# A change to a kernel

A Trainium2 kernel in Tile. Each change is traced through the code before it is run; then its result is given, and at the end why.

## The inputs

From the reference program:

~~~python
kernel_name = 'mk_sandwich_d1_jaxref_r4_75e187'
~~~

The reference program's inputs, by name, type and shape:

~~~text
L0_attn_hidden_states: float32 [8, 512, 1024]
L0_attn_Wq: float32 [1024, 1024]
L0_attn_Wk: float32 [1024, 1024]
L0_attn_Wv: float32 [1024, 1024]
L0_attn_Wo: float32 [1024, 1024]
L0_ffn_weight: float32 [1024, 1024]
L0_ffn_bias: float32 [1024]
L0_ffn_lora_A: float32 [3, 16, 1024]
L0_ffn_lora_B: float32 [3, 1024, 16]
L0_ffn_lora_start_indices: int32 [4]
~~~

## The kernel

This version passes the check below. Parts that the changes do not touch are left out, as marked.

~~~python
from collections import defaultdict
from contextlib import ExitStack
import concourse.bass as bass
import concourse.tile as tile
from concourse import mybir
from concourse.bass import ts
from concourse.masks import make_identity
from concourse._compat import with_exitstack
F32 = mybir.dt.float32
I32 = mybir.dt.int32
AF = mybir.ActivationFunctionType
ALU = mybir.AluOpType
PSUM = bass.MemoryType.PSUM
DRAM = bass.MemoryType.DRAM
P = 128
B, S, E = 8, 512, 1024
HEADS, HD = 16, 64
NT = S // P
NK = E // P
NH = NK // 2
HT = S // 2
NG = 2
HALF = 512
# ... lines 24 to 27 left out
ALL = slice(None)
PRODUCTS = [
    ("L11", "R11", "a"),
    ("S2", "T2", "b"),
    ("S1", "T1", "c"),
    ("S3", "T3", "b"),
    ("L12", "R21", "a"),
    ("L22", "T4", "d"),
    ("S4", "R22", "c"),
]
NP = len(PRODUCTS)
GROUPS = {
    "P1": ("L11", "R11", "A"),
    "P2": ("L12", "R21", "c11"),
    "P3": ("S4", "R22", "A"),
    "P4": ("L22", "T4", "c21"),
    "P5": ("S1", "T1", "c22"),
    "P6": ("S2", "T2", "U"),
    "P7": ("S3", "T3", "c12"),
# ... lines 47 to 49 left out
SUB = 256
SUBS = {
    "P1": ("L11", "R11", "a"),
    "P2": ("L12", "R21", "a"),
    "P3": ("S4", "R22", "c"),
    "P4": ("L22", "T4", "d"),
    "P5": ("S1", "T1", "c"),
    "P6": ("S2", "T2", "b"),
    "P7": ("S3", "T3", "b"),
}
SLOTS = ["P6", "P1", "P3", "P5", "P4", "P7", "P2"]
QK = {"P1": "A", "P2": "B", "P6": "D", "P7": "E", "P4": "F", "P5": "D", "P3": "E"}
ACCS = {"a": 1, "b": 2, "c": 2, "d": 1}
SLOT_L = {"L11": 0, "L12": 1, "S3": 2, "L22": 3, "S1": 4, "S2": 5, "S4": 6}
SLOT_R = {"R11": 0, "R21": 1, "T3": 2, "R22": 3, "T1": 4, "T2": 5, "T4": 6}
# ... lines 65 to 70 left out
class Product:
# ... lines 72 to 84 left out
    def drain(self, n):
# ... lines 86 to 89 left out
        elif n == 2:
            add(self._tmp("u2"), t["p1"], "b")
        elif n == 4:
            add(t["p1"], t["p1"], "b")
            add(self.dest(1, 1), t["p1"], "c")
        elif n == 5:
            nc.scalar.copy(self.dest(0, 0), acc["a"])
        elif n == 6:
            add(self.dest(1, 0), t["p1"], "d")
        elif n == 7:
            add(self.dest(0, 1), t["u2"], "c")
@with_exitstack
def sandwich_kernel(
# ... lines 103 to 105 left out
    wqk: bass.AP,
    wv: bass.AP,
    wo: bass.AP,
    wf: bass.AP,
    lora_a: bass.AP,
    lora_b: bass.AP,
    bias: bass.AP,
    starts: bass.AP,
    rope: bass.AP,
    lora_idx: bass.AP,
    out: bass.AP,
):
    nc = tc.nc
    ctx.enter_context(tc.manual_schedule())
    const = ctx.enter_context(tc.tile_pool(name="const", bufs=1))
    dram = ctx.enter_context(tc.tile_pool(name="dram", bufs=1, space=DRAM))
    ident = const.tile([P, P], F32, name="ident")
    make_identity(nc, ident)
    eps = const.tile([P, 1], F32, name="eps")
    nc.gpsimd.memset(eps, EPS)
    eps_sd = const.tile([P, 1], F32, name="eps_sd")
    attn = [dram.tile([P, NG, 2, 7, 2, P], F32, name=f"attn_{b}") for b in range(B)]
    x1d = [dram.tile([P, NT, E], F32, name=f"x1_{b}") for b in range(B)]
    x1t = [dram.tile([P, NT, NK, P], F32, name=f"x1t_{b}") for b in range(B)]
# ... lines 130 to 136 stand in the diff
        got = []
        for e in evs:
            if isinstance(e, tuple) and e[0] == "pe":
                got.append(e[1]())
        if filler:
            filler()
        got = iter(got)
        for e in evs:
            if not isinstance(e, tuple):
                e()
            elif e[0] == "post":
                e[1](next(got))
    def at(tick, fn, kind=None):
        events[tick].append((kind, fn) if kind else fn)
    def run_rest():
        for k in sorted(events):
            run(k, None)
        assert not events, sorted(events)
    N2 = len(GROUPS) * NP
    env = {}
    LW = {"wv": {}, "wo": {}, "wf": {}}
    RX = {}
# ... lines 159 to 184 stand in the diff
        g, h = int(n[1]) - 1, int(n[2]) - 1
        open_right(pool, q, n)
        if q < B:
            nc.sync.dma_start(out=RX[q, n], in_=attn[q][:, g, h])
            return
        src = x1t[q - B]
        nc.sync.dma_start(
            out=RX[q, n][:, 0:4].rearrange("p (t k) c n -> p t (k c n)", t=2),
            in_=src[:, 2 * h : 2 * h + 2, ts(g, NH), :].rearrange("p t k n -> p t (k n)"),
        )
    def sub_right(q, n, eng):
        t = RX[q, n]
        for out, x, y in SUM_R:
            eng.tensor_tensor(t[:, out], t[:, x], t[:, y], op=ALU.subtract)
    def sum_right(pool, q, n, eng, part=slice(0, 3)):
        x, y = {"T1": ("R12", "R11"), "T2": ("R22", "T1"), "T4": ("R21", "T2"), "T3": ("R22", "R12")}[n]
        if (q, n) in RX:
            pass
        elif n == "T3":
            RX[q, n] = RX[q, "R12"]
        else:
            open_right(pool, q, n)
        for c in (slice(0, 2), slice(2, 4), slice(4, 7))[part]:
            eng.tensor_tensor(RX[q, n][:, c], RX[q, x][:, c], RX[q, y][:, c], op=ALU.subtract)
    def next_roles():
        old = dict(role)
        for new, was in (("R11", "R11"), ("R21", "R21"), ("R12", "T4"), ("R22", "T1"),
                         ("T1", "R12"), ("T2", "T2"), ("T4", "R22")):
# ... lines 213 to 217 left out
    class Group:
        def __init__(self, q, g):
            self.q, self.name = q, f"{q}_{g}"
            self.L, self.R, self.tag = GROUPS[g]
            self.W = LW["wv" if q < 0 else "wo" if q < B else "wf"]
            self.lora = LORA.get(g) if q >= B else None
            self.acc, self.t, self.opened = {}, {}, False
        def product(self, p):
            l, r, a = SUBS[p]
            first = a not in self.acc
            if first:
                self.acc[a] = env["acc"].tile(
                    [P, SUB], F32, tag=a, bufs=ACCS[a], name=f"acc{a}_{self.name}"
                )
            acc = self.acc[a]
            left, right = self.W[self.L], RX[self.q, self.R]
            for k in range(2):
                nc.tensor.matmul(
                    acc, lhsT=right[:, SLOT_R[r], k, :], rhs=left[:, SLOT_L[l], k, :],
                    start=(first and k == 0), stop=True, skip_group_check=True,
                )
            if self.lora and p in LORA_SUB:
                half, cols = self.lora
                i, c = LORA_SUB[p]
                nc.tensor.matmul(
                    acc, lhsT=hts[self.q - B][:, cols[c], :],
                    rhs=env["lb"][:, half * HALF + i * SUB : half * HALF + (i + 1) * SUB],
                    start=False, stop=True, skip_group_check=True,
                )
        def dest(self, i, j):
# ... lines 248 to 250 left out
            return C[self.q, self.tag][:, j, ts(i, SUB)]
        def drain(self, p):
            acc, t = self.acc, self.t
            add = lambda out, x, a: nc.vector.tensor_tensor(out, acc[a], x, op=ALU.add)
            if p == "P1":
                for n, k in (("p1", 1), ("u2", 2)):
                    t[n] = env["tmp"].tile([P, SUB], F32, tag=n, bufs=k, name=f"{n}_{self.name}")
                nc.scalar.copy(t["p1"], acc["a"])
                add(t["u2"], t["p1"], "b")
            elif p == "P7":
# ... lines 261 to 263 left out
            elif p == "P2":
                nc.scalar.copy(self.dest(0, 0), acc["a"])
            elif p == "P3":
                add(self.dest(0, 1), t["u2"], "c")
    def combine(q, out, x, y, eng):
        for j in (ALL,) if eng is nc.vector else (0, 1):
            eng.tensor_tensor(C[q, out][:, j], C[q, x][:, j], C[q, y][:, j], op=ALU.add)
    COMBINE = (
        (18, nc.vector, "c11", "c11", "A"), (38, nc.gpsimd, "c21", "c21", "c12"),
        (45, nc.vector, "U", "U", "A"), (46, nc.vector, "c22", "c22", "U"),
        (47, nc.gpsimd, "c21", "c21", "U"), (48, nc.vector, "c12", "c12", "c22"),
        (52, nc.vector, "c22", "c22", "A"),
    )
    def products(q0, count, order):
        cur, before, todo = None, None, None
        def fill(q, g, p):
            nonlocal cur, before, todo
# ... lines 281 to 287 left out
            if todo:
                todo[0].drain(todo[1])
            todo = (group, name) if group else None
        for n in range(count * N2 + 4):
            q, m = divmod(n, N2)
            g, p = divmod(m, NP)
            run(n, lambda q=q, g=g, p=p: fill(q0 + q, g, p))
    ln = {}
    def stats(key, srcs, step):
        small = env["small"]
        if step == 0:
            ln[key] = small.tile([P, 2, 6], F32, tag="bnst", name=f"bn_{key}")
        if step < 2:
            nc.vector.bn_stats(ln[key][:, step, :], srcs[step])
        if step == 1:
# ... lines 303 to 305 left out
        if step == 2:
# ... lines 307 to 310 left out
        if step == 3:
# ... lines 312 to 317 left out
    def norm(key, dst, src):
        rs, nb = ln[key]
        nc.scalar.activation(dst, src, AF.Identity, bias=nb, scale=rs)
    stay, operands, early, psum = ExitStack(), ExitStack(), ExitStack(), ExitStack()
    right = lambda to, name, bufs=1: to.enter_context(
        tc.tile_pool(name=name, bufs=bufs, side="right")
# ... lines 324 to 327 left out
    gvp, wvp, wvl = (right(operands, name) for name in ("gv", "wv", "wvl"))
    ps_p = env["acc"] = psum.enter_context(tc.tile_pool(name="ps_p0", bufs=1, space=PSUM))
    ps_t = psum.enter_context(tc.tile_pool(name="ps_t0", bufs=2, space=PSUM))
    xp = early.enter_context(tc.tile_pool(name="xp", bufs=4))
    chp = early.enter_context(tc.tile_pool(name="ch0", bufs=1))
    xs = {}
    dve, pool = nc.vector, nc.gpsimd
    def load_x(b, t):
        xs[b, t] = xp.tile([P, E], F32, tag="x", name=f"x_{b}_{t}")
        nc.sync.dma_start(out=xs[b, t], in_=x[b, ts(t, P), :])
    def stats_x(b, t, step):
        stats(f"v{b}_{t}", [xs[b, t][:, ts(h, HALF)] for h in range(2)], step)
    def norm_x(b, t):
        for h in range(2):
            v = xs[b, t][:, ts(h, HALF)]
            norm(f"v{b}_{t}", v, v)
    def transpose_x(b, t, g):
        pt = ps_t.tile([P, NH, P], F32, tag="tp", name=f"ptx_{b}_{t}_{g}")
        for k in range(NH):
            nc.tensor.transpose(pt[:, k, :], xs[b, t][:, ts(NH * g + k, P)], ident)
        return pt
    def keep_x(b, t, g, pt):
        h, c = divmod(t, 2)
# ... lines 351 to 356 left out
    def store_operand(b, n):
        m = SLOT_R[n]
        nc.sync.dma_start(out=xop[b // 2][:, 7 * m : 7 * m + 7, b % 2], in_=RX[b - B, n])
    def store_v(b, tag, half, h):
        nc.sync.dma_start(out=vd[b][:, 2 * h : 2 * h + 2, ts(half, HALF)], in_=C[b - B, tag])
    def plan_x(b, base):
# ... lines 363 to 373 left out
                at(base + k + c, lambda t=t, g=g: transpose_x(b, t, g), "pe")
                at(base + k + c, lambda pt, t=t, g=g: keep_x(b, t, g, pt), "post")
            at(base + k + 3, lambda n=n: sub_right(b - B, n, pool))
        for n, k in (("T1", 38), ("T2", 45), ("T4", 52), ("T3", 63)):
            eng = dve if n in ("T1", "T3") else pool
            for m in range(3):
                at(
                    base + k + (m if eng is dve else 0),
                    lambda n=n, m=m, eng=eng: sum_right(gvp, b - B, n, eng, slice(m, m + 1)),
                )
        for n, k in (
            ("R11", 18), ("R21", 25), ("R22", 40), ("T1", 44), ("T2", 54), ("T4", 60), ("T3", 69)
        ):
            at(base + k, lambda n=n: store_operand(b, n))
    def prepare(t):
        for m in range(4):
            stats_x(0, t, m)
        norm_x(0, t)
    tags = {"L11": "L11", "L12": "L12", "L22": "L22", "L21": "S3"}
    nc.scalar.activation(eps_sd, eps, AF.Sqrt)
    for n in (0, 1, "L11", 2, 3, "L12", "L22", "L21"):
# ... lines 395 to 414 stand in the diff
            at(3 + 2 * g + t - 2, lambda pt, t=t, g=g: keep_x(0, t, g, pt), "post")
    for k, n in ((5, "R12"), (7, "R22")):
        at(k, lambda n=n: sub_right(-B, n, dve))
    for k, n in ((6, "T1"), (8, "T2"), (9, "T4"), (21, "T3")):
        for m in range(3):
# ... lines 420 to 429 stand in the diff
        base = b * N2
        if b + 1 < B:
            plan_x(b + 1, base)
        for k, *op in COMBINE:
# ... lines 434 to 446 stand in the diff
            else:
# ... lines 448 to 465 stand in the diff
    phase_a, streams, work2 = ExitStack(), ExitStack(), {}
    def start_ring():
        early.close()
        work2["ring"] = streams.enter_context(tc.tile_pool(name="ring", bufs=9))
        for n in range(8):
            load_slot(n)
    slots = {}
    def load_slot(n):
        if n >= UQ * N2:
            return
        u, m = divmod(n, N2)
        g, bp = divmod(u, B // 2)
        l, r, _ = GROUPS[list(QK)[m // NP]]
# ... lines 479 to 485 stand in the diff
            slots[n].append(t)
    CU = {}
    def open_cu(u, tag):
        CU[u, tag] = cq.tile([P, 2, 2, 2, 2, P], F32, tag=tag, name=f"{tag}_q{u}")
    def quad_group(u, m):
        n0 = u * N2 + m * NP
        def mm(acc, p, first):
            ls, xs_ = slots.pop(n0 + p)
            for w in range(2):
                for k in range(2):
                    nc.tensor.matmul(
                        acc[:, :, w, :], lhsT=ls[:, k, w, :], rhs=xs_[:, :, k, :],
                        start=(first and w == 0 and k == 0), stop=True, skip_group_check=True,
                    )
        name = list(QK)[m]
        opened = []
        def dest(i, j):
            if not opened:
                opened.append(1)
                open_cu(u, QK[name])
            return CU[u, QK[name]][:, i, j]
        return Product(nc, ps_p, pw, [P, 2, 2, P], f"q{u}_{name}", mm, dest)
    def add_cu(u, out, x, i, eng):
        o, x = CU[u, out][:, i], CU[u, x][:, i]
        eng.tensor_tensor(o, o, x, op=ALU.add)
    qk = {}
    def rotate(u, j, q, step, m={}):
        e, o = (CU[u, n][:, q] for n in (("B", "F"), ("E", "D"))[j])
# ... lines 514 to 518 left out
        if step == 0:
            for i in range(2):
                m[i] = pw.tile([P, 2, 4, P], F32, tag=f"m{i}", name=f"m{i}_{u}_{j}_{q}")
            nc.vector.tensor_tensor(m[0], ov, tab[1], op=ALU.mult)
            nc.vector.tensor_tensor(m[1], ev, tab[1], op=ALU.mult)
        elif step == 1:
            nc.vector.tensor_tensor(ev, ev, tab[0], op=ALU.mult)
            nc.vector.tensor_tensor(ov, ov, tab[0], op=ALU.mult)
        elif step == 2:
            nc.gpsimd.tensor_tensor(ev, ev, m[0], op=ALU.add)
            nc.gpsimd.tensor_tensor(ov, ov, m[1], op=ALU.add)
        else:
            for h in range(4):
                i = 2 * q + h // 2
                if (u, i) not in qk:
                    qk[u, i] = work2["qk"].tile([P, NT, 2, 2, P], F32, tag="qk", name=f"qk_{u}_{i}")
                for c, v in ((0, e), (1, o)):
                    r = (h % 2) * HD + c * 32
                    nc.sync.dma_start(
                        out=qk[u, i][r : r + 32, 2 * j : 2 * j + 2], in_=v[h * 32 : (h + 1) * 32]
                    )
    def plan_unit(u, base):
# ... lines 541 to 547 stand in the diff
        for j, q, ticks in (
# ... lines 549 to 555 stand in the diff
    ops = {}
    class Pair:
        def __init__(self, u, n):
            self.u = u
            self.i, self.s = divmod(n, 2)
            self.g, bp = divmod(u, B // 2)
            self.b = 2 * bp + self.s
            self.name = f"{u}_{n}"
            self.pr, self.sm, self.ps = {}, {}, {}
        def load(self):
            self.v = work2["v"].tile([P, NT, P], F32, tag="v", name=f"v_{self.name}")
            nc.sync.dma_start(out=self.v, in_=vd[self.b][:, :, ts(NH * self.g + self.i, P)])
        def scores(self, qbs):
            qT, kT = (qk[self.u, self.i][:, :, self.s, w] for w in range(2))
            ps = ps_s.tile([P, 2, S], F32, tag="s", name=f"s_{self.name}_{qbs[0]}")
            at = 0
            for qb in qbs:
                L = (qb + 1) * P
                for j in range(2):
                    r = slice(j * HD, (j + 1) * HD)
                    nc.tensor.matmul(
                        ps[:, j, at : at + L],
# ... lines 578 to 615 left out
        def transpose(self, qbs):
            if qbs[0] == 0:
                self.pT = [
                    work2["work"].tile([P, NT, S], F32, tag="pT", name=f"pT_{self.name}_{j}")
                    for j in range(2)
                ]
            self.pt = []
            for j in range(2):
                pt = ps_t.tile([P, NT, P], F32, tag="tp", name=f"ptp_{self.name}_{qbs[0]}_{j}")
                n = 0
                for qb in qbs:
                    for kb in range(qb + 1):
                        nc.tensor.transpose(pt[:, n, :], self.pr[qb][:, j, ts(kb, P)], ident)
                        n += 1
                self.pt.append(pt)
        def keep(self, qbs):
            for j in range(2):
# ... lines 633 to 636 left out
                else:
                    (qb,) = qbs
                    copy(self.pT[j][:, : qb + 1, ts(qb, P)], self.pt[j][:, : qb + 1, :])
        def values(self):
            self.po = po = ps_v.tile([P, S], F32, tag="v", name=f"po_{self.name}")
            for kb in range(NT):
                for j in range(2):
                    nc.tensor.matmul(
                        po[j * HD : (j + 1) * HD, kb * P :],
                        lhsT=self.v[:, kb, ts(j, HD)],
                        rhs=self.pT[j][:, kb, kb * P :],
                        start=(kb == 0),
                        stop=(kb == NT - 1),
                    )
        def store(self):
            key = self.b, self.g
            if key not in ops:
                ops[key] = work2["ops"].tile([P, 2, 7, 2, P], F32, tag="ops", name=f"ops_{self.b}_{self.g}")
            kq, i = divmod(self.i, 2)
            nc.vector.tensor_copy(
                ops[key][:, :, kq : kq + 3 : 2, i, :],
                self.po[:, :].rearrange("p (h t n) -> p h t n", h=2, t=2),
            )
        def sum(self, step):
            t = ops[self.b, self.g]
            if step < 4:
                out, x, y = SUM_R[step]
                nc.gpsimd.tensor_tensor(t[:, :, out], t[:, :, x], t[:, :, y], op=ALU.subtract)
            else:
                nc.sync.dma_start(out=attn[self.b][:, self.g], in_=t)
        def plan(self, base, last):
            A, B2, C3 = (0, 1), (2,), (3,)
            at(base, lambda: self.scores(A), "pe")
# ... lines 670 to 676 stand in the diff
                at(base + k - 2, lambda qbs=qbs: self.scale(qbs))
                at(base + k, lambda qbs=qbs: self.transpose(qbs), "pe")
                at(base + k, lambda _, qbs=qbs: self.keep(qbs), "post")
            at(base + last, self.values, "pe")
            at(base + last, lambda _: self.store(), "post")
            if self.i == NH - 1:
                for m, k in enumerate((14, 15, 16, 17, 19)):
                    at(base + k, lambda m=m: self.sum(m))
    products(-B, B, lambda q: ORDER)
    psum.close()
    operands.close()
    late = {k - (B * N2 + 4): events[k] for k in sorted(events)}
    events.clear()
    events.update(late)
    cq, pw, trig, chp = (
        streams.enter_context(tc.tile_pool(name=name, bufs=1)) for name in ("cq", "pw", "trig", "ch")
    )
    ps_p = phase_a.enter_context(tc.tile_pool(name="ps_p", bufs=3, space=PSUM))
    ps_s = phase_a.enter_context(tc.tile_pool(name="ps_s", bufs=1, space=PSUM))
    ps_t = phase_a.enter_context(tc.tile_pool(name="ps_t", bufs=2, space=PSUM))
    ps_v = phase_a.enter_context(tc.tile_pool(name="ps_v", bufs=1, space=PSUM))
    cos = trig.tile([P, S], F32, name="cos")
# ... lines 699 to 711 left out
            out=mask[:, S - P :], in_=mask[:, S - P :], compare_op=ALU.is_ge, fill=MASK_VAL,
            base=0, pattern=[[-1, P]], channel_multiplier=1,
        )
        select_adapters(ac)
    def select_adapters(ac):
        nc.sync.dma_start(out=idx_sb, in_=lora_idx)
        st_i = ac.tile([P, 4], I32, name="st_i")
        nc.sync.dma_start(out=st_i, in_=starts.to_broadcast([P, 4]))
        st_f = ac.tile([P, 4], F32, name="st_f")
        nc.vector.tensor_copy(st_f, st_i)
        le = ac.tile([P, 4, B], F32, name="le")
        for n in range(4):
            nc.vector.tensor_scalar(
                le[:, n, :], idx_sb[:, 2:], st_f[:, n : n + 1], None, op0=ALU.is_ge
            )
        low = ac.tile([P, B], F32, name="low")
        nc.vector.tensor_scalar(low, le[:, 0, :], -1.0, 2.0, op0=ALU.mult, op1=ALU.add)
        nc.vector.tensor_tensor(low, low, le[:, 1, :], op=ALU.mult)
        nc.vector.tensor_tensor(low, low, le[:, 0, :], op=ALU.add)
        nc.vector.tensor_scalar(sel, le[:, 3, :], 3.0, None, op0=ALU.add)
        nc.vector.tensor_tensor(sel, sel, low, op=ALU.subtract)
        nc.vector.tensor_tensor(sel, sel, le[:, 2, :], op=ALU.mult)
# ... lines 734 to 742 stand in the diff
        u, m = divmod(n, N2)
        m, p = divmod(m, NP)
        if p == 0:
            before, cur = cur, quad_group(u, m)
        cur.product(p)
        if p:
            cur.drain(p)
        elif before:
            before.drain(NP)
        load_slot(n + 8)
    for u in range(UQ + 1):
# ... lines 754 to 765 stand in the diff
        else:
            run(base, lambda: cur.drain(NP))
            for k in range(base + 1, base + 4):
                run(k, None)
# ... lines 770 to 791 stand in the diff
        wop2 = a.enter_context(tc.tile_pool(name="w2b", bufs=1, side="right"))
        cp = a.enter_context(tc.tile_pool(name="cp", bufs=1, side="right"))
        lc = a.enter_context(tc.tile_pool(name="lc", bufs=1, side="right"))
        rows = a.enter_context(tc.tile_pool(name="rows", bufs=3, side="right"))
        small = a.enter_context(tc.tile_pool(name="small2", bufs=3, side="right"))
        tmp = a.enter_context(tc.tile_pool(name="tmp2", bufs=1, side="right"))
        ps_p = a.enter_context(tc.tile_pool(name="ps_p2", bufs=1, space=PSUM))
        ps_t = a.enter_context(tc.tile_pool(name="ps_t2", bufs=2, space=PSUM))
        env.update(acc=ps_p, cp=cp, tmp=tmp, small=small, cbufs=2)
        la_sb = lc.tile([P, NK, HD], F32, name="la_sb")
        nc.gpsimd.memset(la_sb, 0.0)
        nc.sync.dma_start(out=la_sb[:, :, 0:NR], in_=lora_a.rearrange("(k p) r -> p k r", p=P))
        lb_sb = lc.tile([P, E], F32, name="lb_sb")
        nc.gpsimd.memset(lb_sb, 0.0)
        env["lb"] = lb_sb
        nc.sync.dma_start(out=lb_sb[0:NR, :], in_=lora_b)
        nc.sync.dma_start(out=lb_sb[HD : HD + NR, :], in_=lora_b)
        nc.sync.dma_start(out=lb_sb[NR : NR + 1, :], in_=bias)
        NQ = 2 * B
        hto = {}
        def load_ht(b):
            t = hts[b] = lc.tile([P, 9, P], F32, tag="htb", name=f"htb_{b}")
# ... lines 814 to 818 left out
        def halves(q, t):
            h, j = divmod(t, 2)
# ... lines 821 to 823 left out
        def load_row(q, t):
            row[q, t] = rows.tile([P, E], F32, tag="row", name=f"row_{q}_{t}")
            src = x[q, ts(t, P), :] if q < B else x1d[q - B][:, t, :]
            nc.sync.dma_start(out=row[q, t], in_=src)
        def add_row(q, t, h):
            c = halves(q, t)[h]
            nc.gpsimd.tensor_tensor(c, c, row[q, t][:, ts(h, HALF)], op=ALU.add)
        def store_rows(q, t):
            for h, c in enumerate(halves(q, t)):
                dst = x1d[q][:, t, ts(h, HALF)] if q < B else out[q - B, ts(t, P), ts(h, HALF)]
                nc.sync.dma_start(out=dst, in_=c)
        xT = {}
        def transpose_x1(q, t, g):
# ... lines 837 to 839 left out
            for k in range(NH):
                nc.tensor.transpose(pt[:, k, :], row[q, t][:, ts(NH * g + k, P)], ident)
            return pt
        def keep_x1(q, t, g, pt):
            nc.scalar.copy(xT[q, t // 2][:, t % 2, ts(g, NH), :], pt)
# ... lines 845 to 850 left out
                    start=(k < 2), stop=(k >= NK - 2),
                )
            return ph
        def lora_keep(q, h, ph):
            ht = hto[q, h] = lc.tile([P, 2 * P], F32, tag="ht", name=f"ht_{q}_{h}")
            nc.vector.tensor_scalar(
                ht, ph[:, 0:2, :], sel[:, q : q + 1], idx_sb[:, 1:2], op0=ALU.mult, op1=ALU.add
            )
        def store_x1(q, h):
            nc.sync.dma_start(out=htd[q][:, h * 2 * P : (h + 1) * 2 * P], in_=hto[q, h])
            nc.sync.dma_start(out=x1t[q][:, 2 * h : 2 * h + 2], in_=xT[q, h])
        def plan_right(q, base):
            at(base + 6, next_roles)
            for n, k in (("R11", 10), ("R21", 17), ("R12", 24), ("R22", 31)):
                at(base + k, lambda n=n: load_right(gp, q, n))
                if q >= B:
                    at(base + k + 4, lambda n=n: sub_right(q, n, nc.gpsimd))
            for n, k in (("T1", 38), ("T2", 45), ("T4", 52), ("T3", 63)):
                eng = nc.vector if q >= B and n in ("T1", "T3") else nc.gpsimd
                for m in range(3):
                    at(
                        base + k + (m if eng is nc.vector else 0),
# ... lines 873 to 901 stand in the diff
                key = f"{'o' if q < B else 'y'}{q}_{t}"
                at(k + 2, lambda t=t: load_row(q, t))
                for m in range(4):
                    at(k + m, lambda t=t, m=m, key=key: stats(key, halves(q, t), m))
                for h in range(2):
                    at(k + 4 + h, lambda t=t, h=h, key=key: norm(key, halves(q, t)[h], halves(q, t)[h]))
                    at(k + 6 + h, lambda t=t, h=h: add_row(q, t, h))
                at(k + 12, lambda t=t: store_rows(q, t))
                if q < B:
                    key = f"x{q}_{t}"
                    for m in range(4):
                        at(k + 12 + m, lambda t=t, m=m, key=key: stats(key, halves(q, t), m))
                    for h in range(2):
                        at(k + 16 + h, lambda t=t, h=h, key=key: norm(
                            key, row[q, t][:, ts(h, HALF)], halves(q, t)[h]
                        ))
                    for g in range(2):
                        at(k + 20 + g, lambda t=t, g=g: transpose_x1(q, t, g), "pe")
                        at(k + 20 + g, lambda pt, t=t, g=g: keep_x1(q, t, g, pt), "post")
                    if t % 2:
                        at(k + 23, lambda t=t: lora_in(q, t // 2), "pe")
                        at(k + 23, lambda ph, t=t: lora_keep(q, t // 2, ph), "post")
                        at(k + 26, lambda t=t: store_x1(q, t // 2))
        def plan_last(q, base):
# ... lines 926 to 934 left out
                sd = small.tile([P, 1], F32, tag="sd", name=f"sd_{key}")
                nc.scalar.activation(sd, mv[:, 1:2], AF.Sqrt, bias=eps, scale=1.0)
                ln[key] = mv, sd
            def end(t, h, eng):
                key = f"y{q}_{t}"
                c = halves(q, t)[h]
                norm(key, c, c)
                eng.tensor_tensor(c, c, row[q, t][:, ts(h, HALF)], op=ALU.add)
                nc.sync.dma_start(out=out[q - B, ts(t, P), ts(h, HALF)], in_=c)
            def sum_c12(j):
                nc.vector.tensor_tensor(
                    C[q, "c12"][:, j, :], C[q, "A"][:, j, :], C[q, "U"][:, j, :], op=ALU.add
                )
            dve, pool = nc.vector, nc.gpsimd
            for t in range(3):
                at(base + 34, lambda t=t: load_row(q, t))
            for t in range(2):
                at(base + 46 + t, lambda t=t: [ready(t, 0), ready(t, 1), moments_of(t)])
                at(base + 47 + t, lambda t=t: [stats(f"y{q}_{t}", None, 3), end(t, 0, pool), end(t, 1, pool)])
            at(base + 48, lambda: [load_row(q, 3), ready(2, 1)])
            at(base + 49, lambda: [sum_c12(0), ready(2, 0), moments_of(2), ready(3, 1)])
# ... lines 956 to 968 stand in the diff
                plan_right(q + 1, base)
            if q >= B - 1 and q + 1 < NQ:
                k = 10 if q == B - 1 else 52
                at(base + k, lambda q=q: load_ht(q + 1 - B))
                at(base + k + (6 if q == B - 1 else 1), lambda q=q: sub_ht(q + 1 - B))
            if q == B - 1:
                plan_left(base)
            dve, pool = nc.vector, nc.gpsimd
            for k, e, res, l, r in (
                (18, dve, "c11", "c11", "A"), (38, pool, "c21", "c21", "c12"), (45, dve, "U", "U", "A"),
                (46, dve, "c22", "c22", "U"), (47, pool, "c21", "c21", "U"),
                (48, dve, "c12", "c12", "c22"), (52, dve, "c22", "c22", "A"),
            ) if q + 1 < NQ else (
                (18, dve, "U", "U", "A"), (31, dve, "c12", "c12", "U"), (33, dve, "U", "U", "c22"),
                (34, pool, "c22", "c22", "c12"), (39, pool, "c11", "c11", "A"),
                (45, dve, "c21", "c21", "c12"),
            ):
                at(base + k, lambda a=(q, res, l, r, e): combine(*a))
            if q + 1 < NQ:
                plan_rows(q, base)
            else:
                plan_last(q, base)
        products(0, NQ, lambda q: ORDER if q + 1 < NQ else LAST)
        run_rest()
    gp.release()
    wop.release()
_OUTS = [((B, S, E), "float32")]
def _shape_constants():
    import numpy as np
    inv_freq = np.float32(1.0) / np.power(
        np.float32(10000.0), np.arange(0, HD, 2, dtype=np.float32) / np.float32(HD)
    )
    ang = np.arange(S, dtype=np.float32)[:, None] * inv_freq[None, :]
    rope = np.stack([np.tile(np.cos(ang).T, (4, 1)), np.tile(np.sin(ang).T, (4, 1))])
    idx = np.zeros((P, B + 2), np.float32)
    idx[:, 0] = -1
    for r in (0, HD):
        idx[r : r + NR, 0] = np.arange(NR) // RANK + 2
    idx[NR, 1] = 1
    idx[:, 2:] = np.arange(B)[None, :]
    return rope.astype(np.float32), idx
def kernel(
    L0_attn_hidden_states,
    L0_attn_Wq,
    L0_attn_Wk,
    L0_attn_Wv,
    L0_attn_Wo,
    L0_ffn_weight,
    L0_ffn_bias,
    L0_ffn_lora_A,
    L0_ffn_lora_B,
    L0_ffn_lora_start_indices,
):
    import numpy as np
    import concourse.bacc as bacc
    from concourse.bass_utils import run_bass_kernel_spmd
    def by_octets(w):
        w = np.asarray(w).reshape(2, 2, 2, P, NG, 2, 4, HD // 2, 2)
        w = w.transpose(4, 2, 3, 8, 0, 5, 1, 6, 7).reshape(NG, 2, P, 4, 4, 2, 64)
        return w.transpose(0, 1, 5, 2, 3, 4, 6)
# ... lines 1029 to 1041 stand in the diff
        "starts": np.asarray(L0_ffn_lora_start_indices).reshape(1, 4),
        "rope": rope,
        "lora_idx": idx,
    }
    nc = bacc.Bacc("TRN2", target_bir_lowering=False, num_devices=1, dynamic_dma_scratch_size=1024)
    arrays, args = {}, []
    for name, a in given.items():
        a = np.ascontiguousarray(a)
        arrays[f"in_{name}_dram"] = a
        args.append(
            nc.dram_tensor(
                f"in_{name}_dram", a.shape, mybir.dt.from_np(a.dtype), kind="ExternalInput"
            ).ap()
        )
    for i, (shape, dtype) in enumerate(_OUTS):
        args.append(
            nc.dram_tensor(
                f"out_{i}_dram", shape, mybir.dt.from_np(np.dtype(dtype)), kind="ExternalOutput"
            ).ap()
        )
    with tile.TileContext(nc) as tc:
        sandwich_kernel(tc, *args)
    r = run_bass_kernel_spmd(nc, [arrays], core_ids=[0])
    return r.results[0]["out_0_dram"]
~~~

## The check

Each version is built for the chip and then run in the instruction-level simulator with its race detector on. The run must end, and the outputs must be finite and agree with the reference within bounds. A version can fail by a data race, a semaphore race, a deadlock, NaN or inf, wrong values, a read of memory that it has not written, or a refusal by the build. The simulator fills memory that was never written with NaN and refuses most reads of bytes that still belong to an earlier tile. Tile gives a tile its slot at its first write; tiles of one tag take their slots in the order in which the code first writes them, while other ready work may be reordered; a deadlock over slots is found when the kernel is built.

## Change 1, to the kernel above

~~~diff
--- before.py
+++ after.py
@@ -130,7 +130,8 @@
     htd = [dram.tile([P, S], F32, name=f"ht_{b}") for b in range(B)]
     vd = [dram.tile([P, NT, E], F32, name=f"vd_{b}") for b in range(B)]
     xop = [dram.tile([P, 49, 2, 2, P], F32, name=f"xop_{n}") for n in range(B // 2)]
-    wop_d = [dram.tile([P, 49, 2, 2, P], F32, name=f"wqk_{g}") for g in range(NG)]
+    wqk_d = [dram.tile([P, 49, 2, 2, P], F32, name=f"wqk_{g}") for g in range(NG)]
+    w2_d = {n: dram.tile([P, 49, 2, SUB], F32, name=f"{n}_d") for n in ("wo", "wf")}
     events = defaultdict(list)
     def run(tick, filler):
         evs = events.pop(tick, [])
@@ -159,26 +160,27 @@
     C = {}
     hts = {}
     role = {n: i for i, n in enumerate(("R11", "R21", "R12", "R22", "T1", "T2", "T4"))}
-    def load_left(pool, src, name, n, tag):
+    def load_left(pool, src, n, tag):
         i, j = int(n[1]) - 1, int(n[2]) - 1
-        t = LW[name]["S3" if n == "L21" else n] = pool.tile(
-            [P, 7, 2, SUB], F32, tag=tag, name=f"{name}_{n}"
-        )
+        t = LW["wv"]["S3" if n == "L21" else n] = pool.tile([P, 7, 2, SUB], F32, tag=tag, name=f"wv_{n}")
         nc.sync.dma_start(out=t[:, 0:4], in_=src[i, j])
-    def sub_left(name, n, step, eng):
-        t = LW[name][n]
+    def sub_left(n, step, eng):
+        t = LW["wv"][n]
         out, x, y, op = SUM_L[step]
         eng.tensor_tensor(t[:, out], t[:, x], t[:, y], op=op)
-    def sum_left(pool, name, n, tag, part, eng):
-        W = LW[name]
+    def sum_left(pool, n, part, eng):
+        W = LW["wv"]
         x, y, op = {
             "S1": ("S3", "L22", ALU.add), "S3": ("L11", "S3", ALU.subtract),
             "S2": ("S1", "L11", ALU.subtract), "S4": ("L12", "S2", ALU.subtract),
         }[n]
         if n not in W:
-            W[n] = pool.tile([P, 7, 2, SUB], F32, tag=tag, name=f"{name}_{n}")
+            W[n] = pool.tile([P, 7, 2, SUB], F32, tag=n, name=f"wv_{n}")
         c = slice(2 * part, min(2 * part + 2, 7))
         eng.tensor_tensor(W[n][:, c], W[x][:, c], W[y][:, c], op=op)
+    def load_sums(pool, name, n, tag):
+        t = LW[name][n] = pool.tile([P, 7, 2, SUB], F32, tag=tag, name=f"{name}_{n}")
+        nc.sync.dma_start(out=t, in_=w2_d[name][:, 7 * SLOT_L[n] : 7 * SLOT_L[n] + 7])
     def open_right(pool, q, n):
         RX[q, n] = pool.tile([P, 7, 2, P], F32, tag=f"g{role[n]}", name=f"{n}_{q}")
     def load_right(pool, q, n):
@@ -395,20 +397,20 @@
         if isinstance(n, int):
             load_x(0, n)
         else:
-            load_left(wvp if n == "L21" else wvl, wv, "wv", n, tags[n])
+            load_left(wvp if n == "L21" else wvl, wv, n, tags[n])
     for t in range(2):
         prepare(t)
     for g in range(2):
         for t in range(2):
             keep_x(0, t, g, transpose_x(0, t, g))
     for k in range(4):
-        sub_left("wv", "L11", k, dve)
+        sub_left("L11", k, dve)
     sub_right(-B, "R11", dve)
     at(0, lambda: sub_right(-B, "R21", dve))
     for t in (2, 3):
         at(t - 2, lambda t=t: prepare(t))
     for k in range(4):
-        at(2 + k // 2, lambda k=k: sub_left("wv", "L12", k, dve))
+        at(2 + k // 2, lambda k=k: sub_left("L12", k, dve))
     for g in range(2):
         for t in (2, 3):
             at(3 + 2 * g + t - 2, lambda t=t, g=g: transpose_x(0, t, g), "pe")
@@ -420,10 +422,10 @@
             at(k + m // 2, lambda n=n, m=m: sum_right(gvp, -B, n, dve, slice(m, m + 1)))
     for k, n in ((11, "L22"), (13, "S3")):
         for m in range(4):
-            at(k + m // 2, lambda n=n, m=m: sub_left("wv", n, m, dve))
+            at(k + m // 2, lambda n=n, m=m: sub_left(n, m, dve))
     for k, n, eng in ((16, "S1", dve), (24, "S3", dve), (29, "S2", dve), (34, "S4", pool)):
         for m in range(4):
-            at(k + m, lambda n=n, m=m, eng=eng: sum_left(wvp, "wv", n, n, m, eng))
+            at(k + m, lambda n=n, m=m, eng=eng: sum_left(wvp, n, m, eng))
     for n, k in (("R11", 1), ("R21", 4), ("R22", 9), ("T1", 12), ("T2", 13), ("T4", 16), ("T3", 30)):
         at(k, lambda n=n: store_operand(0, n))
     for b in range(B):
@@ -434,13 +436,13 @@
             at(base + k, lambda b=b, op=op: combine(b - B, *op[1:], op[0]))
         for k, tag, half, h in ((22, "c11", 0, 0), (53, "c21", 1, 0), (54, "c12", 1, 1), (57, "c22", 0, 1)):
             at(base + k, lambda b=b, tag=tag, half=half, h=h: store_v(b, tag, half, h))
-    def plan_wqk(chunks, pool, g, n, ticks):
-        k, w, half = n // 4, n // 2 % 2, n % 2
+    def plan_sums(pool, name, src, dst, ticks):
+        cell = {}
         def load():
-            t = chunks[g, n] = pool.tile([P, 7, 7, 64], F32, tag="chunk", name=f"wc_{g}_{n}")
-            nc.sync.dma_start(out=t[:, 0:4, 0:4], in_=wqk[g, k, w, half])
+            t = cell["t"] = pool.tile([P, 7, 7, 64], F32, tag="chunk", name=f"wc_{name}")
+            nc.sync.dma_start(out=t[:, 0:4, 0:4], in_=src)
         def sums(m):
-            t = chunks[g, n]
+            t = cell["t"]
             out, x, y, op = SUM_L[m % 4]
             if m < 4:
                 out, x, y = (t[:, i, 0:4] for i in (out, x, y))
@@ -448,18 +450,24 @@
                 out, x, y = (t[:, :, i] for i in (out, x, y))
             nc.gpsimd.tensor_tensor(out, x, y, op=op)
         def store():
-            nc.sync.dma_start(
-                out=wop_d[g][:, :, k, w, ts(half, 64)],
-                in_=chunks[g, n][:, :, :, :].rearrange("p r s n -> p (r s) n"),
-            )
+            nc.sync.dma_start(out=dst, in_=cell["t"][:, :, :, :].rearrange("p r s n -> p (r s) n"))
         at(ticks[0], load)
         for m in range(8):
-            at(ticks[1] + m * ticks[2], lambda m=m: sums(m))
-        at(ticks[3], store)
-    chunks = {}
+            at(ticks[1] + m, lambda m=m: sums(m))
+        at(ticks[2], store)
+    def plan_part(pool, name, n, ticks):
+        if name in NG_NAMES:
+            g, (k, w, half) = NG_NAMES[name], (n // 4, n // 2 % 2, n % 2)
+            src, dst = wqk[g, k, w, half], wqk_d[g][:, :, k, w, ts(half, 64)]
+        else:
+            k, c = divmod(n, 4)
+            src = {"wo": wo, "wf": wf}[name][k, c]
+            dst = w2_d[name][:, :, k, ts(c, 64)]
+        plan_sums(pool, f"{name}_{n}", src, dst, ticks)
+    NG_NAMES = {"g0": 0, "g1": 1}
     for n, b in enumerate((1, 2, 3, 3, 4, 5, 6, 7)):
         base = b * N2 + (22 if n == 3 else 0)
-        plan_wqk(chunks, chp, 0, n, (base, base + 4, 1, base + 16))
+        plan_part(chp, "g0", n, (base, base + 4, base + 16))
     at((B - 1) * N2 + 34, lambda: start_ring())
     UQ = NG * B // 2
     PAIRS = B
@@ -479,7 +487,7 @@
         sl, sr, _ = PRODUCTS[m % NP]
         slots[n] = []
         for tag, src, i in (
-            ("ls", wop_d[g], 7 * SLOT_L[l] + SLOT_L[sl]), ("xs", xop[bp], 7 * SLOT_R[r] + SLOT_R[sr])
+            ("ls", wqk_d[g], 7 * SLOT_L[l] + SLOT_L[sl]), ("xs", xop[bp], 7 * SLOT_R[r] + SLOT_R[sr])
         ):
             t = work2["ring"].tile([P, 2, 2, P], F32, tag=tag, name=f"{tag}_{n}")
             nc.sync.dma_start(out=t, in_=src[:, i])
@@ -541,7 +549,7 @@
         dve, pool = nc.vector, nc.gpsimd
         for k, eng, out, x in (
             (15, pool, "B", "A"), (22, pool, "A", "D"), (29, pool, "E", "A"), (36, pool, "F", "E"),
-            (43, dve, "A", "D"), (44, dve, "D", "E"), (50, dve, "E", "A"),
+            (43, dve, "A", "D"), (44, dve, "D", "E"), (50 if u + 1 < UQ else 49, dve, "E", "A"),
         ):
             for i in range(2):
                 at(base + k, lambda out=out, x=x, i=i, eng=eng: add_cu(u, out, x, i, eng))
@@ -549,7 +557,7 @@
             (0, 0, (39, 40, 41, 43)), (0, 1, (46, 47, 48, 50)),
         ) + (
             ((1, 0, (51, 52, 53, 55)), (1, 1, (54, 55, 56, 58)))
-            if u + 1 < UQ else ((1, 0, (50,) * 4), (1, 1, (51,) * 4))
+            if u + 1 < UQ else ((1, 0, (49,) * 4), (1, 1, (50,) * 4))
         ):
             for step in range(4):
                 at(base + ticks[step], lambda j=j, q=q, step=step: rotate(u, j, q, step))
@@ -670,7 +678,7 @@
             at(base, lambda _: self.exps(A), "post")
             at(base + 2, lambda: self.scores(B2), "pe")
             at(base + 2, lambda _: self.exps(B2), "post")
-            at(base + 2, self.load)
+            at(base - 4, self.load)
             at(base + 4, lambda: self.scores(C3), "pe")
             at(base + 4, lambda _: self.exps(C3), "post")
             for k, qbs in ((6, A), (8, B2), (10, C3)):
@@ -734,9 +742,14 @@
         nc.vector.tensor_tensor(sel, sel, low, op=ALU.add)
         nc.vector.tensor_scalar(sel, sel, idx_sb[:, 0:1], None, op0=ALU.is_equal)
     at(10, start_attention)
-    for n in range(8):
-        base = n // 2 * N2 + (2, 20)[n % 2]
-        plan_wqk(chunks, chp, 1, n, (base, base + 4, 1, base + 14))
+    todo = [("g1", n) for n in range(8)], [(w, n) for w in ("wo", "wf") for n in range(8)]
+    for u in range(UQ):
+        starts_at = (2, 20) if u == 0 else (0, 13, 25, 37) if u == 4 else (0, 16, 32)
+        for n, k in enumerate(starts_at):
+            name = todo[0 if u < UQ // 2 and n < 2 else 1].pop(0)
+            base = u * N2 + k
+            plan_part(chp, *name, (base, base + 3, base + 12))
+    assert not todo[0] and not todo[1]
     cur, before = None, None
     def unit_product(n):
         nonlocal cur, before
@@ -754,12 +767,14 @@
         base = u * N2
         if u < UQ:
             plan_unit(u, base)
-        if u:
+        if 0 < u < UQ - 1:
             for n in range(PAIRS):
-                if u == UQ - 1:
-                    Pair(u - 1, n).plan(base + 10 + 5 * n, 11)
-                else:
-                    Pair(u - 1, n).plan(base + 10 + (n * N2 + PAIRS // 2) // PAIRS, 12)
+                Pair(u - 1, n).plan(base + 8 + (n * N2 + PAIRS // 2) // PAIRS, 12)
+        elif u == UQ - 1:
+            for n in range(PAIRS):
+                Pair(u - 1, n).plan(base + 8 + 5 * n, 11)
+            for n in range(PAIRS):
+                Pair(u, n).plan(base + 48 + 6 * n, 12)
         if u < UQ:
             for n in range(base, base + N2):
                 run(n, lambda n=n: unit_product(n))
@@ -770,22 +785,17 @@
             streams.close()
             wop = tc.alloc_tile_pool(name="w2", bufs=1)
             gp = tc.alloc_tile_pool(name="g2", bufs=1)
-            load_left(wop, wo, "wo", "L11", "L11")
+            load_sums(wop, "wo", "L11", "L11")
             load_right(gp, 0, "R11")
-            load_left(wop, wo, "wo", "L12", "L12")
+            load_sums(wop, "wo", "L12", "L12")
             load_right(gp, 0, "R21")
             load_right(gp, 0, "R12")
             load_right(gp, 0, "R22")
-            load_left(wop, wo, "wo", "L22", "L22")
-            load_left(wop, wo, "wo", "L21", "S3")
-            k = base + 6
-            for n in ("L11", "L12", "T1", "T2", "T4", "L22", "S3"):
-                for m in range(3 if n[0] == "T" else 4):
-                    if n[0] == "T":
-                        at(k, lambda n=n, m=m: sum_right(gp, 0, n, nc.gpsimd, slice(m, m + 1)))
-                    else:
-                        at(k, lambda n=n, m=m: sub_left("wo", n, m, nc.gpsimd))
-                    k += 1
+            load_sums(wop, "wo", "L22", "L22")
+            load_sums(wop, "wo", "S1", "S1")
+            for k, n in ((14, "T1"), (18, "T2"), (22, "T4"), (26, "T3")):
+                for m in range(3):
+                    at(base + k + m, lambda n=n, m=m: sum_right(gp, 0, n, nc.gpsimd, slice(m, m + 1)))
             run_rest()
     phase_a.close()
     with ExitStack() as a:
@@ -873,29 +883,9 @@
                         lambda n=n, m=m, eng=eng: sum_right(gp, q, n, eng, slice(m, m + 1)),
                     )
         def plan_left(base):
-            dve = nc.vector
-            for n, tag, k, sums in (
-                ("L11", "L11", 10, (18, 20, 22, 24)), ("L12", "L12", 17, (25, 27, 29, 31)),
-                ("L21", "L22", 24, (32, 34, 36, 38)), ("L22", "S1", 31, (39, 40, 41, 42)),
-            ):
-                pool = wop2 if tag == "S1" else wop
-                at(base + k, lambda n=n, tag=tag, pool=pool: load_left(pool, wf, "wf", n, tag))
-                for m in range(4):
-                    at(
-                        base + sums[m],
-                        lambda n=n, m=m: sub_left("wf", "S3" if n == "L21" else n, m, nc.gpsimd),
-                    )
-            for n, tag, eng, ticks in (
-                ("S1", "S3", dve, (47, 50, 53, 54)), ("S3", None, dve, (59, 60, 66, 67)),
-                ("S2", "S2", nc.gpsimd, (58, 60, 62, 64)), ("S4", "S4", nc.gpsimd, (70, 72, 74, 76)),
-            ):
-                for m in range(4):
-                    at(
-                        base + ticks[m],
-                        lambda n=n, tag=tag, m=m, eng=eng: sum_left(
-                            wop if tag == "S3" else wop2, "wf", n, tag, m, eng
-                        ),
-                    )
+            for n, k in zip(("L11", "L12", "L22", "S1", "S3", "S2", "S4"), range(10, 59, 7)):
+                pool = wop2 if n in ("S2", "S3", "S4") else wop
+                at(base + k, lambda n=n, pool=pool: load_sums(pool, "wf", n, n))
         def plan_rows(q, base):
             for t in range(NT):
                 k = base + 55 + 7 * t
@@ -956,13 +946,8 @@
             at(base + 52, lambda: [sum_c12(1), ready(3, 0), moments_of(3), stats(f"y{q}_2", None, 3),
                                    stats(f"y{q}_3", None, 3)])
             at(base + 53, lambda: [end(2, 0, pool), end(2, 1, dve), end(3, 0, pool), end(3, 1, dve)])
-        for n, k, eng in (
-            ("S1", 15, nc.vector), ("S3", 20, nc.vector), ("S2", 24, nc.gpsimd), ("S4", 33, nc.gpsimd)
-        ):
-            for h in range(4):
-                at(k + h, lambda n=n, h=h, eng=eng: sum_left(wop2, "wo", n, n, h, eng))
-        for h in range(3):
-            at(24 + h, lambda h=h: sum_right(gp, 0, "T3", nc.vector, slice(h, h + 1)))
+        for n in ("S3", "S2", "S4"):
+            load_sums(wop2, "wo", n, n)
         for q in range(NQ):
             base = q * N2
             if q + 1 < NQ:
@@ -1029,13 +1014,16 @@
     def by_quarters(w):
         w = np.asarray(w).reshape(2, 2, 2, P, 2, 2, SUB)
         return w.transpose(4, 0, 3, 5, 1, 2, 6).reshape(2, 2, P, 4, 2, SUB)
+    def by_parts(w):
+        w = w.reshape(2, 2, P, 4, 2, 4, 64).transpose(4, 5, 2, 0, 1, 3, 6)
+        return w.reshape(2, 4, P, 4, 4, 64)
     rope, idx = _shape_constants()
     given = {
         "x": L0_attn_hidden_states,
         "wqk": np.stack([by_octets(L0_attn_Wq), by_octets(L0_attn_Wk)], axis=2),
         "wv": by_quarters(L0_attn_Wv),
-        "wo": by_quarters(L0_attn_Wo),
-        "wf": by_quarters(np.asarray(L0_ffn_weight).T),
+        "wo": by_parts(by_quarters(L0_attn_Wo)),
+        "wf": by_parts(by_quarters(np.asarray(L0_ffn_weight).T)),
         "lora_a": np.asarray(L0_ffn_lora_A).reshape(NR, E).T,
         "lora_b": np.asarray(L0_ffn_lora_B).transpose(0, 2, 1).reshape(NR, E),
         "bias": np.asarray(L0_ffn_bias).reshape(1, E),
~~~

### Trace

**Step 1. Hunks in order.**
- DRAM: `wop_d` becomes `wqk_d`; new `w2_d["wo"/"wf"]`, `[P, 49, 2, 256]`.
- `load_left`, `sub_left`, `sum_left` are fixed to `wv`; new `load_sums` DMAs seven slots of `w2_d` into a `[P,7,2,SUB]` tile.
- The wv callers drop arguments.
- `plan_wqk` becomes `plan_sums` plus `plan_part`; tag `chunk`, pool `chp`; g0 ticks +0, +4, +16.
- `load_slot` reads `wqk_d`.
- `plan_unit`: in the last unit E+=A moves from 50 to 49, rotates from 50/51 to 49/50.
- `Pair.load` moves from base+2 to base-4.
- The g1 loop becomes a `todo` schedule for g1, wo and wf.
- Pairs start 2 ticks earlier; pairs of unit 7 are planned inside unit 7 at 48+6n.
- Unit UQ: wo tiles are loaded with sums; T1, T2, T4, T3 on GpSimd at 14 to 28.
- `plan_left`: seven loads at 10, 17, ..., 52.
- Phase b: S3, S2, S4 loaded into `wop2`; the S sums and the T3 sum are removed.
- Host: `by_parts`.

**Step 2. Does the host layout match the slots?** `by_quarters` gives `(i, j, P, 4, 2, 256)`, the inner index being column quarter*2 + row quarter, so 0..3 = L11, L12, L21, L22. `by_parts` reshapes to `(i, j, P, inner, k, c, 64)`; the transpose `(4,5,2,0,1,3,6)` gives `(k, c, P, i, j, inner, 64)`, reshaped to `(2,4,P,4,4,64)`. The outer index i*2+j is again L11, L12, L21, L22, which matches `SLOT_L` with L21 in S3's place. `src[k, c]` is `[P,4,4,64]` and fits `t[:, 0:4, 0:4]`. The store writes row 7*r+s, columns 64c, of half k. `load_sums` takes rows `7 * SLOT_L[n]` to +7: outer n, inner 0..6, which `Group.product` indexes as `left[:, SLOT_L[l], k, :]`. The layout agrees.

**Step 3. Are both levels summed?** m=0..3 uses `t[:, i, 0:4]` and fills outer rows 4..6; m=4..7 uses `t[:, :, i]` on all seven rows. `SUM_L` itself is left out, but its tuple is the one that `sub_left` applies to the same slots. Every one of the 49 positions is therefore written before the store at +12, the sums running from +3 to +10. Operands are SBUF only, legal for GpSimd.

**Step 4. Does the `todo` schedule count out?** N2=49, UQ=8. g1 takes two chunks in each of units 0..3, 8 in all. The other list takes 0, 1, 1, 1, 4, 3, 3, 3 = 16. Both lists empty, so the assert holds.

**Step 5. Can two chunks meet in the single `chunk` slot?** Spacing is 18 in unit 0 and 16 elsewhere, against a life of 12. Unit 4 has 0, 13, 25, 37: at tick 25 the store of the second chunk and the load of the third coincide. The store was appended first by the earlier `plan_part`, and `run` walks the list in order; tick 37 is alike. The last store is at 343+44=387, before `streams.close()` after tick 395. In the early phase the last g0 store is 343+16=359, before `early.close()` at 377.

**Step 6. Are the sums stored before they are read?** The last g1 chunk is stored at 147+16+12=175; unit 4's first slot is loaded at tick 188 (`load_slot(n + 8)`, 188+8=196). wo part 7 is stored in unit 5 at 245+12, wf part 7 at 387. `load_sums` for wo comes after tick 395 and for wf in phase b. The `w2_d` tiles are tracked, so DRAM reads wait for those stores.

**Step 7. Is E complete when the last unit adds A at 49?** QK order puts P3 last, ticks 42 to 48; its `drain(7)` writes `dest(0, 1)` at tick 392 as the filler. `run` calls `filler()` before plain events, so E is complete before `add_cu` at 392. The adds were appended before the rotates, so `rotate(7,1,0)` sees E+A. The shared `m` dict: `rotate(7,0,1)` uses m in step 2 at 391, and the new m is made at 392. Its step 3 at 393 does not touch m. That order holds.

**Step 8. Do the early pairs of unit 7 read unfinished qk?** Pair(7,0) has `scores(A)` at 391 with qb 0 and 1, needing token blocks 0, 1, that is j=0, sent at 343+43=386. `scores(B2)` at 393 needs j=1 for q=0, sent at 392. Pair(7,4), the first with q=1, starts at 415, after 393. For an ordinary unit, Pair(0,0) starts at 57 and B2 at 59, with j=1 sent at 55.

**Step 9. PSUM slots.** `ps_s` has one buffer, and a tick emits all "pe" work before "post", so two scores in one tick would block. Spacing 5 gives {0,2,4} and {5,7,9}; spacing 6 is clear. Pair(6,7): 386, 388, 390; Pair(7,0): 391, 393, 395. Pair(5,7) ends at 349 and Pair(6,0) begins at 351. Transposes: 392, 394, 396 against 397. At 397 the values of Pair(6,7) stand before the transpose of Pair(7,0), being planned first. Values run at 397 and 403. No collision.

**Step 10. How many `v` tiles are live?** Load at -4, values at +12 with spacing 6: loads at -4, 2, 8, 14; the fourth comes after the values at 12, so three are live. With last=11 and spacing 5: loads at -4, 1, 6, 11; at 11 the values are "pe" and precede the plain load, again three. Seams: Pair(6,2) loads at 357 as Pair(5,7)'s values run at 357; Pair(7,0) loads at 387 with Pair(6,5)'s values at 387. Three everywhere, never four. The earlier code needed two. The `v` pool is created in lines left out, so its buffer count cannot be seen; with two, a load would wait on values emitted later, and a deadlock would follow if those values needed work behind that load on its queue. This stays open.

**Step 11. `ops` and `qk` slots.** Attn stores at base+19: Pair(6,6) at 400, Pair(6,7) at 405; Pair(7,0) stores at 403 and Pair(7,1) at 409. Two are live, as in the steady state of the passing code (18 against 19). qk tiles of unit 7 still open at 386 and 393, while Pair(6,7)'s last scores move from 392 to 390, which eases them.

**Step 12. Phase b tags.** `wop` holds L11, L12, L22, S1 and `wop2` holds S3, S2, S4: 4 and 3 tiles of 14,336 bytes, the same count as before. COMBINE timings (c11 by 18, c12 by 38, U by 45, last A by 52) imply the group order L11, L12, L22, S1, S3, S2, S4. The wf loads at 10+7g follow group g's last product at 7g+9, the same margin as the old L11 load. wf S3 is first read at 49+28, after its load at 38.

**Step 13. T3 moved.** T3 writes over R12; T1, the other reader of R12, is emitted at base+14..16, T3 at 26..28. `GROUPS` never reads R12. The chain T1, T2, T4 runs in order on tracked tiles.

**Step 14. Weighing.** Layout, counts, ordering and slot seams all close. The riskiest new access is `at(base - 4, self.load)`: its third live `v` tile needs three buffers, which no printed line shows. The ticks meet exactly three at every seam, closed by `run` emitting "pe" `self.values` before the plain load. The forecast is a pass, with a slot deadlock as the main alternative.

Verdict before the run: it passes the check (chance of passing: 77 in 100).

### Result

The version passed the check.

## Why change 1 passed

A near version read memory that it had not written, or went out of bounds:

~~~text
RuntimeError: Attempt to read data for sbuf tensor qk_7_0_13607 (id: 2510) accessed memory that's potentially conflicting with
  - qk_5_3_10850 (line 542, id: 1979)
~~~

From that version to this one:

~~~diff
--- before.py
+++ after.py
@@ -550,5 +550,5 @@
         for k, eng, out, x in (
             (15, pool, "B", "A"), (22, pool, "A", "D"), (29, pool, "E", "A"), (36, pool, "F", "E"),
-            (43, dve, "A", "D"), (44, dve, "D", "E"), (50, dve, "E", "A"),
+            (43, dve, "A", "D"), (44, dve, "D", "E"), (50 if u + 1 < UQ else 49, dve, "E", "A"),
         ):
             for i in range(2):
@@ -558,5 +558,5 @@
         ) + (
             ((1, 0, (51, 52, 53, 55)), (1, 1, (54, 55, 56, 58)))
-            if u + 1 < UQ else ((1, 0, (50,) * 4), (1, 1, (51,) * 4))
+            if u + 1 < UQ else ((1, 0, (49,) * 4), (1, 1, (50,) * 4))
         ):
             for step in range(4):
~~~

The tightest place is the last unit, u = 7, base 343. Its pairs now start inside the unit, at `base + 48 + 6 * n`, so Pair(7,0) starts at 391 and `scores(B2)` runs at 393. That call covers query block 2 and reads key blocks 0 to 2, so it needs the half of `qk_7_0` that `rotate` stores with j = 1.

`run` calls the "pe" entries first, then the filler, then the plain events. A store planned for the same tick as a score is therefore written later in the program. This rule comes from the code.

In the near version `((1, 0, (50,) * 4)` put the j = 1 store at 343 + 50 = 393, behind `scores(B2)`. The message says that a read of `qk_7_0` met bytes possibly still belonging to `qk_5_3`. It does not name the reader; `scores(B2)` of Pair(7,0) is likely, being the only access to the j = 1 half emitted before its store.

The passing version has `(1, 0, (49,) * 4)`, so the store is emitted at 392. E is ready by then: `run(base, lambda: cur.drain(NP))` runs `drain(7)` as the filler of tick 392, and the `add_cu` moved to 49 stands before the `rotate` calls, because `plan_unit` appends it first.

On a chip. No chip run of this version is shown, and a pass in the simulator leaves that open.

The trace in hindsight. The forecast was right. Steps 7 and 8 decided it: j = 1 is sent at 392, ahead of B2 at 393, with E complete. Step 14 ranked the `v` load as riskier, and the near run failed at `qk` instead.

Step 5, "16 elsewhere", is false at the seams: successive loads lie 29 ticks apart from unit 0 to 1, 12 from unit 4 to 5, and 17 at the other seams. At 245 a store and a load share a tick; the store was planned first. Step 11, "18 against 19", counts from Pair 7's start; across an ordinary seam the new `ops` write comes 24 ticks after Pair 6's start, against 19 for its store.

Step 3 leaned on the unseen `SUM_L`, step 12 on an inferred group order. The pass settles the `v` pool doubt of step 10 for the build.

To carry over. When consumers are moved into the unit that produces their data, compare ticks for each part of a tile, and count a plain store in the same tick as a "pe" read as coming after it in `run`.
